# Front projection loop: V product moved ahead of the Q/K products, with PSUM bank assignment and semaphore waits rearranged to match

A Trainium2 kernel in raw Bass, reviewed for correctness before it was run.

## The reference

~~~python
import numpy as np
import jax
import jax.numpy as jnp
def _softmax(x, axis=-1):
    return jax.nn.softmax(x, axis=axis)
def _gelu(x):
    return jax.nn.gelu(x, approximate=True)
def _silu(x):
    return jax.nn.silu(x)
def _sigmoid(x):
    return jax.nn.sigmoid(x)
def _layernorm(x, axis=-1, eps=1e-05):
    m = jnp.mean(x, axis=axis, keepdims=True)
    v = jnp.var(x, axis=axis, keepdims=True)
    return (x - m) / jnp.sqrt(v + eps)
def _scatter_add(tgt, idx, src, axis=0):
    return tgt.at[idx].add(src)
def _segment_sum(src, seg, n):
    return jax.ops.segment_sum(src, seg, n)
kernel_name = 'mk_sandwich_d1_jaxref_r8_30a805'
def setup_inputs(seed: int=0):
    np.random.seed(seed)
    _w = jnp.asarray
    def _L0_attn_setup():
        import jax, jax.numpy as jnp
        import numpy as np
        import math
        D_MODEL = 256
        N_HEADS = 16
        D_HEAD = D_MODEL // N_HEADS
        key = jax.random.key(seed)
        ks = jax.random.split(key, 6)
        B, S, D = (4, 256, D_MODEL)
        scale = 1.0 / math.sqrt(D)
        x = jax.random.normal(ks[0], (B, S, D), dtype=jnp.float32)
        Wq = jax.random.normal(ks[1], (D, D), dtype=jnp.float32) * scale
        Wk = jax.random.normal(ks[2], (D, D), dtype=jnp.float32) * scale
        Wv = jax.random.normal(ks[3], (D, D), dtype=jnp.float32) * scale
        Wo = jax.random.normal(ks[4], (D, D), dtype=jnp.float32) * scale
        bo = jax.random.normal(ks[5], (D,), dtype=jnp.float32) * 0.01
        return {'x': x, 'Wq': Wq, 'Wk': Wk, 'Wv': Wv, 'Wo': Wo, 'bo': bo}
    _L0_attn_in = _L0_attn_setup()
    def _L0_ffn_setup():
        import jax, jax.numpy as jnp
        import numpy as np
        B, S, D, H = (4, 256, 256, 1024)
        def fwht(x):
            orig_shape = x.shape
            n = orig_shape[-1]
            x = x.reshape(-1, n)
            h = 1
            while h < n:
                xb = x.reshape(-1, n // (2 * h), 2, h)
                a = xb[:, :, 0, :]
                b = xb[:, :, 1, :]
                x = jnp.stack([a + b, a - b], axis=2).reshape(-1, n)
                h *= 2
            scale = jnp.asarray(1.0 / np.sqrt(n), dtype=x.dtype)
            return (x * scale).reshape(orig_shape)
        key = jax.random.key(seed)
        kx, k1, k2, k3 = jax.random.split(key, 4)
        x = jax.random.normal(kx, (B, S, D), dtype=jnp.float32)
        W1 = jax.random.normal(k1, (H, D), dtype=jnp.float32) * (1.0 / np.sqrt(D))
        W2 = jax.random.normal(k2, (D, H), dtype=jnp.float32) * (1.0 / np.sqrt(H))
        W3 = jax.random.normal(k3, (H, D), dtype=jnp.float32) * (1.0 / np.sqrt(D))
        return {'x': x, 'W1': W1, 'W2': W2, 'W3': W3}
    _L0_ffn_in = _L0_ffn_setup()
    _d = {'L0_attn_x': _L0_attn_in['x'], 'L0_attn_Wq': _L0_attn_in['Wq'], 'L0_attn_Wk': _L0_attn_in['Wk'], 'L0_attn_Wv': _L0_attn_in['Wv'], 'L0_attn_Wo': _L0_attn_in['Wo'], 'L0_attn_bo': _L0_attn_in['bo'], 'L0_ffn_W1': _L0_ffn_in['W1'], 'L0_ffn_W2': _L0_ffn_in['W2'], 'L0_ffn_W3': _L0_ffn_in['W3']}
    _x0 = _d['L0_attn_x']
    _d['L0_attn_x'] = jax.random.normal(jax.random.fold_in(jax.random.key(seed), 1), (4, 1024, 256), dtype=_x0.dtype)
    del _x0
    return _d
def reference(L0_attn_x, L0_attn_Wq, L0_attn_Wk, L0_attn_Wv, L0_attn_Wo, L0_attn_bo, L0_ffn_W1, L0_ffn_W2, L0_ffn_W3):
    def _L0_attn_ref(x, Wq, Wk, Wv, Wo, bo):
        import jax, jax.numpy as jnp
        import numpy as np
        import math
        D_MODEL = 256
        N_HEADS = 16
        D_HEAD = D_MODEL // N_HEADS
        B, S, D = x.shape
        H, Dh = (N_HEADS, D_HEAD)
        q = (x @ Wq.T).reshape(B, S, H, Dh).transpose(0, 2, 1, 3)
        k = (x @ Wk.T).reshape(B, S, H, Dh).transpose(0, 2, 1, 3)
        v = (x @ Wv.T).reshape(B, S, H, Dh).transpose(0, 2, 1, 3)
        scores = jnp.einsum('bhqd,bhkd->bhqk', q, k) / math.sqrt(Dh)
        causal = jnp.tril(jnp.ones((S, S), dtype=bool))
        scores = jnp.where(causal, scores, -jnp.inf)
        attn = jax.nn.softmax(scores, axis=-1)
        out = jnp.einsum('bhqk,bhkd->bhqd', attn, v)
        out = out.transpose(0, 2, 1, 3).reshape(B, S, D)
        return out @ Wo.T + bo
    def _L0_ffn_ref(x, W1, W2, W3):
        import jax, jax.numpy as jnp
        import numpy as np
        B, S, D, H = (4, 256, 256, 1024)
        def fwht(x):
            orig_shape = x.shape
            n = orig_shape[-1]
            x = x.reshape(-1, n)
            h = 1
            while h < n:
                xb = x.reshape(-1, n // (2 * h), 2, h)
                a = xb[:, :, 0, :]
                b = xb[:, :, 1, :]
                x = jnp.stack([a + b, a - b], axis=2).reshape(-1, n)
                h *= 2
            scale = jnp.asarray(1.0 / np.sqrt(n), dtype=x.dtype)
            return (x * scale).reshape(orig_shape)
        up_gate = jnp.einsum('bsd,hd->bsh', x, W1)
        up_lin = jnp.einsum('bsd,hd->bsh', x, W3)
        hidden = jax.nn.silu(up_gate) * up_lin
        hidden = fwht(hidden)
        out = jnp.einsum('bsh,dh->bsd', hidden, W2)
        return out
    x = L0_attn_x
    x = x + _layernorm(_L0_attn_ref(_layernorm(x, axis=-1), L0_attn_Wq, L0_attn_Wk, L0_attn_Wv, L0_attn_Wo, L0_attn_bo), axis=-1)
    x = x + _layernorm(_L0_ffn_ref(_layernorm(x, axis=-1), L0_ffn_W1, L0_ffn_W2, L0_ffn_W3), axis=-1)
    return x
_drawn_inputs = setup_inputs
def setup_inputs(seed=0):
    import zlib
    import numpy as np
    out = dict(_drawn_inputs(seed))
    spreads = {}
    factors = {}
    for name, (base, spread) in spreads.items():
        noise = np.random.default_rng([zlib.crc32(name.encode()), seed]).standard_normal(out[name].shape)
        drawn = base * np.exp(spread * noise) if base else spread * noise
        out[name] = jnp.asarray(drawn.astype(out[name].dtype))
    for name, factor in factors.items():
        out[name] = (out[name] * factor).astype(out[name].dtype)
    return out
~~~

## The kernel before

This version passed the check below.

Parts that the change does not touch are left out, as marked.

~~~python
from contextlib import ExitStack
import concourse.bass as bass
from concourse import mybir
F32 = mybir.dt.float32
F32R = mybir.dt.float32r
BF16 = mybir.dt.bfloat16
ALU = mybir.AluOpType
ACT = mybir.ActivationFunctionType
AX = mybir.AxisListType
P = 128
B, S, D, H = 4, 1024, 256, 1024
HEADS, DH = 16, 16
HG = 4
KC = D // P
QT = 256
NQ = B * S // QT
NT = B * HEADS // HG
NF = H // P
EPS = 1e-5
SCALE = 0.25
NEG = -1e30
CH = 512
LEAD = 16
MB = 3
STEPS = [(c, kb) for c in range(S // CH) for kb in range(4 * c + 4)]
PIECES = [(p, i, r) for c in range(2) for p in range(2) for i in range(4 * c, 4 * c + 4) for r in range(c + 1)]
NS, NM = len(STEPS), len(PIECES)
M_AT = [0, 3, 3, 2, 2, 2, 2, 2, 2, 2, 2, 2]
M_FROM = [sum(M_AT[:s]) for s in range(NS)]
class Plan:
    def __init__(self, uses, halves, places, lo_before, lo_after):
        self.uses = uses
        self.halves = halves
        self.read = {halves.get(u, at): u for at, u in uses.items()}
        self.hi = {u[1]: 2 * at[0] + at[1] + 2 for at, u in uses.items() if u[0] == "ffn"}
        self.lo_before, self.lo_after = lo_before, lo_after
        self.places = places
FULL = Plan(
    {(0, 0): ("ffn", 0), (0, 1): ("ffn", 1), (1, 0): ("maxT", 1), (1, 1): ("ffn", 2), (2, 0): ("ffn", 3),
     (2, 1): ("lnT", 0), (3, 0): ("ffn", 4), (3, 1): ("qk", 0), (4, 0): ("ffn", 5), (4, 1): ("qk", 1),
     (5, 0): ("attn", 0), (5, 1): ("maxT", 0), (6, 0): ("ffn", 6), (7, 0): ("ffn", 7),
     (8, 0): ("down", 0), (10, 0): ("ln2T", 0), (11, 0): ("v", 0)},
    {("down", 0): (9, 1), ("v", 0): (11, 1)},
    {"reciprocals": (2, 0), "normalise_o": (4, 0), "stats_an": (5, 1), "rstd_an": 6, "shift_an": (6, 1),
     "an": (7, 0), "x1": 7, "stats_x1": (8, 0), "rstd_x1": 8, "xn2": (9, 0)},
    {1: (0,), 5: (4,), 6: (5,), 7: (6,), 8: (7,)}, {1: (1,), 2: (2,), 3: (3,)})
EARLY = Plan(
    {(1, 0): ("maxT", 1), (2, 1): ("lnT", 0), (3, 1): ("qk", 0), (4, 0): ("qk", 1), (4, 1): ("v", 0),
     (5, 1): ("maxT", 0)}, {}, {}, {}, {})
TAIL = Plan(
    {(0, 0): ("ffn", 0), (0, 1): ("ffn", 1), (1, 0): ("ffn", 2), (1, 1): ("ffn", 3), (2, 0): ("ffn", 4),
     (2, 1): ("attn", 0), (3, 0): ("ffn", 5), (3, 1): ("ffn", 6), (4, 0): ("ffn", 7), (8, 0): ("down", 0),
     (10, 0): ("ln2T", 0)},
    {},
    {"reciprocals": (0, 0), "normalise_o": (2, 0), "stats_an": (4, 0), "rstd_an": 5, "shift_an": (5, 0),
     "an": (5, 0), "x1": None, "stats_x1": (5, 1), "rstd_x1": 7, "xn2": (6, 0)},
    {1: (0, 1), 2: (2,), 3: (3, 4), 4: (5,), 5: (6,), 6: (7,)}, {})
FRONT_USES = [("lnT", 0), ("qk", 0), ("qk", 1), ("v", 0)]
def plan_of(second, maxima, wo_stage):
    return TAIL if not (second or maxima) else FULL if wo_stage else EARLY
def uses_of(second, maxima, front, wo_stage, ffn_stage):
    has = {("maxT", 1): second, ("maxT", 0): maxima, "lnT": front, "qk": front, "v": front, "attn": wo_stage, "ln2T": wo_stage,
           "ffn": ffn_stage, "down": ffn_stage}
    uses = plan_of(second, maxima, wo_stage or ffn_stage).uses
    order = [uses[k] for k in sorted(uses)]
    return {u: n for n, u in enumerate(u for u in order if has.get(u, has.get(u[0])))}
def ring(maxima):
    return 2 if maxima else 2 + MB
def diagonal(s):
    c, kb = STEPS[s]
    return kb >= 4 * c
def span(s):
    c, kb = STEPS[s]
    q0 = max(CH * c, P * kb)
    return q0, CH * (c + 1) - q0
def piece(k):
    p, i, r = PIECES[k]
    k0 = 512 * r
    w = min(512, P * (i + 1) - k0)
    return p, i, r, k0, w, k0 + w == P * (i + 1)
def each_body(eng, body):
    body(-1, 1, False, True, True, False, False)
    with eng.Fori(0, 2) as i:
        for par in range(2):
            body(2 * i + par, par, True, True, True, False, False)
    body(4, 0, True, True, True, True, False)
    with eng.Fori(2, 5) as i:
        for par in (1, 2):
            body(2 * i + par, par % 2, True, True, True, True, True)
    with eng.Fori(5, 7) as i:
        for par in (1, 2):
            body(2 * i + par, par % 2, True, True, False, True, True)
    body(15, 1, True, False, False, True, True)
    with eng.Fori(8, 10) as i:
        for par in range(2):
            body(2 * i + par, par, False, False, False, True, True)
    body(20, 0, False, False, False, False, True)
def block(nc, x, wqT, wkT, wvT, woT, bo, w1T, w3T, w2T, had, ident, upper, out):
    ctx = ExitStack()
    with ctx:
        def sb(name, shape, dt=F32):
            return ctx.enter_context(nc.sbuf_tensor(name, shape, dt))
        def sem(name):
            return ctx.enter_context(nc.semaphore(name))
        qk_dram = nc.dram_tensor("qk_scratch", [B, 4, 3, P, S], F32).ap()
        o_dram = nc.dram_tensor("o_scratch", [B, 2, HEADS, 32, CH], F32).ap()
        r_dram = nc.dram_tensor("r_scratch", [NQ, HEADS, QT], F32).ap()
# ... lines 108 to 125 left out
        xT = [sb(f"xT_{n}", [P, KC, QT], F32R) for n in ("hi", "lo")]
        qk = [sb(f"qk_{n}", [P, 4, QT], F32R) for n in ("hi", "lo")]
        v_all = sb("v_all", [P, 2 * S // P, D])
        Qs = [sb(f"Qs{i}", [P, 2, S], F32R) for i in range(2)]
# ... lines 130 to 160 left out
        Sp = ctx.enter_context(nc.psum_tensor("Sp", [P, 2, 512], F32))
        Vp = ctx.enter_context(nc.psum_tensor("Vp", [P, 512], F32))
        XMp = ctx.enter_context(nc.psum_tensor("XMp", [P, 2 + MB, 512], F32))
# ... lines 164 to 166 left out
        consts_in = sem("consts_in")
        proj_in = sem("proj_in")
        w2_in = sem("w2_in")
        w13_in = sem("w13_in")
        small_set = sem("small_set")
        spare_set = sem("spare_set")
        bf_set = sem("bf_set")
        hi_set = sem("hi_set")
        lo_set = sem("lo_set")
        had_done = sem("had_done")
        had_out = sem("had_out")
        fly = sem("fly")
        w2_hi = sem("w2_hi")
        w2_set = sem("w2_set")
        w13_hi = sem("w13_hi")
        w13_set = sem("w13_set")
        xa_in = sem("xa_in")
        a_st, a_mv, a_ve, a_rs, a_xn = (sem(n) for n in ("a_st", "a_mv", "a_ve", "a_rs", "a_xn"))
        a_T, a_hi, a_lo = sem("a_T"), sem("a_hi"), sem("a_lo")
        a_qk, a_qkhi, a_qklo = sem("a_qk"), sem("a_qkhi"), sem("a_qklo")
        qk_out = sem("qk_out")
        a_v, a_vout = sem("a_v"), sem("a_vout")
        stacked = [sem(f"stacked{p}") for p in range(2)]
        vg_set = sem("vg_set")
        m_full, m_red = sem("m_full"), sem("m_red")
        m_all, m_hi, m_cat, m_T, m_row = (sem(n) for n in ("m_all", "m_hi", "m_cat", "m_T", "m_row"))
        mrow_in = [sem(f"mrow_in{c}") for c in range(2)]
        s_full, exp_done = sem("s_full"), sem("exp_done")
        p_masked = sem("p_masked")
        pv_done = sem("pv_done")
        o_copy = sem("o_copy")
        o_out = [sem(f"o_out{c}") for c in range(2)]
        dn_in, rd_out, rb_in, xc_in, oc_in = (sem(n) for n in ("dn_in", "rd_out", "rb_in", "xc_in", "oc_in"))
        c_dr, c_on, c_attn, c_raw, c_an, c_x1, c_xn2 = (
            sem(n) for n in ("c_dr", "c_on", "c_attn", "c_raw", "c_an", "c_x1", "c_xn2"))
        c_st, c_mv, c_ve, c_rs = (sem(n) for n in ("c_st", "c_mv", "c_ve", "c_rs"))
        c_nmr, c_T, c_hi, c_lo = (sem(n) for n in ("c_nmr", "c_T", "c_hi", "c_lo"))
        f_gu, f_th, f_w, f_h, f_hi, f_lo = (sem(n) for n in ("f_gu", "f_th", "f_w", "f_h", "f_hi", "f_lo"))
        f_down, f_raw, f_st, f_mv, f_ve, f_rs, f_nmr, f_yn, f_y, y_out = (
            sem(n) for n in ("f_down", "f_raw", "f_st", "f_mv", "f_ve", "f_rs", "f_nmr", "f_yn", "f_y", "y_out"))
        led = (a_qkhi, a_qklo, s_full, exp_done, pv_done, m_red, a_xn, a_v, a_vout, a_T, qk_out, vg_set, m_row, m_T, *mrow_in, o_copy,
               *o_out, rb_in, c_dr, c_on, c_attn, c_raw, c_x1, c_T, c_lo, f_gu, f_lo, f_down, f_raw, f_y, y_out)
        def after(s, n):
            return n + LEAD if any(s is l for l in led) else n
        x_rows = x.rearrange("b (q j p) d -> (b q) p j d", j=2, p=P)
        out_rows = out.rearrange("b (q j p) d -> (b q) p j d", j=2, p=P)
        blk = ctx.enter_context(nc.Block())
        @blk.sync
        def _(sp):
            def load_xa(a):
                sp.wait_ge(a_xn, after(a_xn, a))
                sp.dma_start(xa[:], x_rows[a % NQ]).then_inc(xa_in, 16)
            def store_qk(a):
                sp.wait_ge(a_qkhi, after(a_qkhi, 2 * a + 2))
                sp.wait_ge(a_qklo, after(a_qklo, 2 * a + 2))
                cols = bass.ds((a % 4) * QT, QT)
                for half, m0_, m1_, slot in ((0, 0, 4, 0), (1, 0, 2, 1), (0, 0, 2, 2), (0, 2, 4, 1), (1, 2, 4, 2)):
                    sp.dma_start(qk_dram[a // 4, m0_:m1_, slot, :, cols].rearrange("m p t -> p m t"),
                                 qk[half][:, m0_:m1_, :].bitcast(F32)).then_inc(qk_out, 16)
            def stack(t, par, p):
                if isinstance(t, int) and t < 2:
                    sp.wait_ge(small_set, 1)
                elif p == 0:
                    sp.wait_ge(s_full, after(s_full, 2 * NS * (t - 1)))
                g = t % 4
                for dst, kind in ((Qs, 0), (Ks, 2)):
                    for half in range(2):
                        rows = bass.ds((g % 2) * 64 + (2 * p + half) * DH, DH)
                        sp.dma_start(dst[par][64 * half:64 * half + 48, p, :].bitcast(F32),
                                     qk_dram[(t // 4) % B, kind + g // 2, :, rows, :]).then_inc(stacked[p], 16)
            def maxima_rows(t, par, c, front=False):
                sp.wait_ge(m_row, after(m_row, 2 * t + c + 1))
                for h in range(HG):
                    row = 64 * (h % 2) + 48
                    if front and h == HG - 1:
                        sp.wait_ge(qk_out, after(qk_out, 80 * (t + 5)))
                    sp.dma_start(Qs[par][row:row + 2, h // 2, c * CH:(c + 1) * CH].bitcast(F32),
                                 mrow[8 * h:8 * h + 8, c, :].bitcast(F32)).then_inc(mrow_in[c], 16)
            def store_o(t, c):
                sp.wait_ge(o_copy, after(o_copy, 2 * t + c + 1))
                sp.dma_start(o_dram[t // 4, c, bass.ds((t % 4) * HG, HG)].rearrange("h r q -> (h r) q"),
                             On[:, c, :]).then_inc(o_out[c], 16)
# ... lines 249 to 274 left out
            def body(t, par, second, maxima, front, wo_stage, ffn_stage):
                if isinstance(t, int) and t == -1:
                    sp.wait_ge(qk_out, after(qk_out, 80 * 4))
                    for p in range(2):
                        stack(0, 0, p)
# ... lines 280 to 304 left out
                if ffn_stage and maxima:
                    store_y(t - 5)
            for s in led:
                sp.sem_inc(s, LEAD)
            sp.dma_start(xa[:], x_rows[0]).then_inc(xa_in, 16)
# ... lines 310 to 329 left out
            for s in stacked:
                sp.wait_ge(s, 64 * (NT + 1))
            sp.wait_ge(qk_out, after(qk_out, 80 * NQ))
            sp.wait_ge(rd_out, 16 * NQ)
            for o in o_out:
                sp.wait_ge(o, after(o, 16 * NT))
        @blk.tensor
        def _(pe):
# ... lines 338 to 345 left out
            def x_read(kind, j, a, t, c, f):
                s, n = {"lnT": lambda: (a_lo, a + 1), "qk": lambda: (a_qklo, 2 * a + j + 1),
                        "v": lambda: (a_vout, a + 1), "maxT": lambda: (m_row, 2 * (t - j) + j + 1),
                        "attn": lambda: (c_raw, c + 1), "ln2T": lambda: (c_lo, c + 1),
                        "ffn": lambda: (f_h, 8 * f + j + 1), "down": lambda: (f_raw, f + 1)}[kind]()
                pe.wait_ge(s, after(s, n))
            def x_part(kind, j, bank, i, a, t, c, f):
                half = Xp[:, bank, i * QT:(i + 1) * QT]
                if kind == "lnT":
                    if i == 0:
                        pe.wait_ge(a_xn, after(a_xn, a + 1))
                    for k in range(2):
                        mm = nc.tensor.transpose(half[:, k * P:(k + 1) * P], xn[:, k, i * P:(i + 1) * P], identF[:])
                    done = a_T
                elif kind == "qk":
                    if i == 0:
                        pe.wait_ge(a_hi, a + 1)
                        pe.wait_ge(a_lo, a + 1)
                    m = 2 * j + i
                    mm = split_products(half, wqk, xT, slice(m * P, (m + 1) * P), slice(0, QT), KC)
                    done = a_qk
                elif kind == "v":
                    mm = split_products(half, xT, wv, slice(i * P, (i + 1) * P), slice(0, D), KC)
                    done = a_v
                elif kind == "maxT":
                    if i == 1:
                        return
                    pe.wait_ge(m_cat, 2 * (t - j) + j + 1)
                    nc.tensor.matmul(Xp[0:32, bank, 0:P], mcat[:, j].rearrange("p h n i -> p (h n i)").bitcast(F32),
                                     identF[:], start=True, stop=True).then_inc(m_T, 1)
                    return
                elif kind == "attn":
# ... lines 378 to 407 left out
            def max_piece(t, par, k):
# ... lines 409 to 411 left out
                for half in range(2):
                    lo, n = 64 * half, 2 * k + half
                    if not (isinstance(t, int) and t == 0 and n < MB):
                        pe.wait_ge(m_red, after(m_red, 2 * NM * t + n - MB + 1))
                    mm = nc.tensor.matmul(Mp[:, n % MB, 0:w], Qs[par][lo:lo + 48, p, i * P:(i + 1) * P],
                                          Ks[par][lo:lo + 48, p, k0:k0 + w], start=True, stop=not diag)
# ... lines 418 to 423 left out
            def scores(t, par, s, p):
                c, kb = STEPS[s]
                q0, n = span(s)
                if kb == 0 and p == 0:
                    pe.wait_ge(mrow_in[c], after(mrow_in[c], 64 * (t + 1)))
                pe.wait_ge(exp_done, after(exp_done, 2 * NS * t + 2 * s + p))
                for half in range(2):
                    lo = 64 * half
                    mm = nc.tensor.matmul(Sp[:, half, 0:n], Ks[par][lo:lo + 50, p, kb * P:(kb + 1) * P],
                                          Qs[par][lo:lo + 50, p, q0:q0 + n], start=True, stop=True)
                mm.then_inc(s_full, 1)
            def pv(t, par, s, part, parts=1):
                c, kb = STEPS[s]
                _, n = span(s)
                lo, hi = part * n // parts, (part + 1) * n // parts
                if part == 0:
                    if s == 0:
                        pe.wait_ge(vg_set, after(vg_set, t + 1))
                    if kb == 0:
                        pe.wait_ge(o_copy, after(o_copy, 2 * t + c))
                    if diagonal(s):
                        pe.wait_ge(p_masked, 8 * t + kb + 1)
                    else:
                        pe.wait_ge(exp_done, after(exp_done, 2 * NS * t + 2 * s + 2))
                for h in range(HG):
                    mm = nc.tensor.matmul(Vp[32 * h:32 * h + 32, CH - n + lo:CH - n + hi], Vg[par][:, kb, h, :],
                                          Pt[:, s % 2, h, lo:hi], start=(kb == 0), stop=(kb == 4 * c + 3))
                if part == parts - 1:
                    mm.then_inc(pv_done, 1)
            def first_uses(t, second, maxima, front, wo_stage, ffn_stage):
                if second:
                    pe.wait_ge(m_row, after(m_row, 2 * t + 1))
                pe.wait_ge(a_vout, after(a_vout, t + 5 if front else NQ))
                if not maxima:
                    pe.wait_ge(m_red, after(m_red, 2 * NM * NT))
                if front:
                    pe.wait_ge(a_qklo, after(a_qklo, 2 * (t + 5)))
                if wo_stage or ffn_stage:
                    pe.wait_ge(c_lo, after(c_lo, t - 4))
                if ffn_stage:
                    pe.wait_ge(f_raw, after(f_raw, t - 5))
            def body(t, par, second, maxima, front, wo_stage, ffn_stage):
                numbers, plan = uses_of(second, maxima, front, wo_stage, ffn_stage), plan_of(second, maxima, wo_stage)
                order = list(numbers)
                counts = (t + 5, t + 1, t - 4, t - 5)
                first_uses(t, second, maxima, front, wo_stage, ffn_stage)
                def use_half(s, place, i):
                    for at, u in plan.uses.items():
                        if u not in numbers or (s, place) != (plan.halves.get(u, at) if i else at):
                            continue
                        n = numbers[u]
                        if i == 0 and n >= ring(maxima):
                            x_read(*order[n - ring(maxima)], *counts)
                        x_part(*u, n % ring(maxima), i, *counts)
                for s in range(NS):
                    m = list(range(M_FROM[s], M_FROM[s] + M_AT[s])) if maxima else []
                    for place in range(2):
                        if len(m) > place:
                            max_piece(t + 1, (par + 1) % 2, m[place])
                        if second:
                            scores(t, par, s, place)
                        use_half(s, place, 0)
                        if place == 1 and len(m) > 2:
                            max_piece(t + 1, (par + 1) % 2, m[2])
                        use_half(s, place, 1)
                        if second and s:
                            parts = 1 if wo_stage or diagonal(s - 1) or STEPS[s - 1][1] == 0 else 2
                            if parts == 2 or place == 1:
                                pv(t, par, s - 1, place if parts == 2 else 0, parts)
                if second:
                    pv(t, par, NS - 1, 0)
            pe.wait_ge(consts_in, 16 * 5)
            pe.wait_ge(hi_set, 4)
            pe.wait_ge(lo_set, 4)
            pe.wait_ge(small_set, 1)
            with pe.Fori(0, 4) as a:
                for n, u in enumerate(FRONT_USES):
                    if n >= 2:
                        x_read(*FRONT_USES[n - 2], a, None, None, None)
                    else:
                        pe.wait_ge(a_vout, after(a_vout, a))
                        pe.wait_ge(a_qklo, after(a_qklo, 2 * a))
                    for i in range(2):
                        x_part(*u, n % 2, i, a, None, None, None)
            pe.wait_ge(bf_set, 2)
            pe.wait_ge(w2_in, 16)
            for c in range(NF):
                if c == NF // 2:
                    pe.wait_ge(had_out, 1)
                mm = nc.tensor.matmul(Sp[:, c // 2 % 2, (c % 2) * D:(c % 2 + 1) * D], hadF[:], raw_w2[:, c, :],
                                      start=True, stop=True)
                if c % 4 == 3:
                    mm.then_inc(had_done, 1)
            pe.wait_ge(had_out, 2)
            def bodies(t, *rest):
                if isinstance(t, int) and t == 4:
                    pe.wait_ge(w2_set, 1)
                    pe.wait_ge(w13_set, 4)
                body(t, *rest)
            each_body(pe, bodies)
        @blk.scalar
        def _(act):
            def copy(dst, src, **kw):
                return nc.scalar.activation(dst, src, ACT.Copy, **kw)
            def x_reader(kind, j, bank, a, t, c, f, reused=True, maxima=True):
                whole = Xp[:, bank, :]
                if kind == "lnT":
                    act.wait_ge(a_T, after(a_T, a + 1))
                    act.wait_ge(a_v, after(a_v, a))
                    copy(xT[0][:].rearrange("p k t -> p (k t)"), whole).then_inc(a_hi, 1)
                elif kind == "qk":
                    act.wait_ge(a_qk, 2 * a + j + 1)
                    if j == 0:
                        act.wait_ge(qk_out, after(qk_out, 80 * a))
                    copy(qk[0][:, 2 * j:2 * j + 2, :], X2(bank)).then_inc(a_qkhi, 1)
                elif kind == "v":
                    act.wait_ge(a_v, after(a_v, a + 1))
                    if reused:
                        act.wait_ge(vg_set, after(vg_set, a - 4))
                    copy(v_all[:, bass.ds(2 * (a % 8), 2), :], X2(bank)).then_inc(a_vout, 1)
                elif kind == "maxT":
                    u = t - j
                    act.wait_ge(m_T, after(m_T, 2 * u + j + 1))
                    act.wait_ge(mrow_in[j], after(mrow_in[j], 64 * u))
                    copy(mrow[:, j, :], Xp[0:32, bank, 0:P]).then_inc(m_row, 1)
                elif kind == "attn":
                    act.wait_ge(c_attn, after(c_attn, c + 1))
                    act.wait_ge(c_x1, after(c_x1, c))
                    copy(an, X2(bank)).then_inc(c_raw, 1)
                elif kind == "ln2T":
                    act.wait_ge(c_T, after(c_T, c + 1))
                    act.wait_ge(f_gu, after(f_gu, 8 * c))
                    copy(nT[0][:].rearrange("p k t -> p (k t)"), whole).then_inc(c_hi, 1)
                elif kind == "ffn":
                    act.wait_ge(f_gu, after(f_gu, 8 * f + j + 1))
                    if j >= 2 and not maxima:
                        act.wait_ge(f_w, 8 * f + j - 1)
                    nc.scalar.activation(th[:, j % 2, :], Xp[:, bank, 0:QT], ACT.Tanh, scale=0.5).then_inc(f_th, 1)
                elif kind == "down":
                    act.wait_ge(f_down, after(f_down, f + 1))
                    act.wait_ge(f_y, after(f_y, f))
                    copy(yr, X2(bank)).then_inc(f_raw, 1)
            def hidden_hi(f, j):
                act.wait_ge(f_h, 8 * f + j + 1)
                if j == 0:
                    act.wait_ge(f_down, after(f_down, f))
                copy(hh[0][:, j, :], hf[:, j % 2, :]).then_inc(f_hi, 1)
            def normalise(n, tile, count, s_nmr, done):
                act.wait_ge(s_nmr, count + 1)
                for i in range(2):
                    last = nc.scalar.activation(tile[:, i, :], tile[:, i, :], ACT.Identity, bias=nmr[:, n, i:i + 1],
                                                scale=rs[:, n, i:i + 1])
                last.then_inc(done, 1)
            def exps(t, s, p):
                _, n = span(s)
                act.wait_ge(s_full, after(s_full, 2 * NS * t + 2 * s + p + 1))
                if p == 0:
                    act.wait_ge(pv_done, after(pv_done, NS * t + s - 1))
                nc.scalar.activation(Pt[:, s % 2, 2 * p:2 * p + 2, 0:n], Sp[:, :, 0:n], ACT.Exp,
                                     scale=SCALE).then_inc(exp_done, 1)
            def copy_o(t, c):
                act.wait_ge(pv_done, after(pv_done, NS * t + 4 + 8 * c))
                act.wait_ge(o_out[c], after(o_out[c], 16 * t))
                copy(On[:, c, :], Vp[:, :]).then_inc(o_copy, 1)
            def body(t, par, second, maxima, front, wo_stage, ffn_stage):
                numbers, plan = uses_of(second, maxima, front, wo_stage, ffn_stage), plan_of(second, maxima, wo_stage)
                for s in range(NS):
                    for place in range(2):
# ... lines 592 to 602 left out
                        if u in numbers:
                            x_reader(*u, numbers[u] % ring(maxima), t + 5, t + 1, t - 4, t - 5, maxima=maxima)
                    if isinstance(t, int) and t == -1 and s == 8:
                        act.wait_ge(fly, 12)
# ... lines 607 to 620 left out
            with act.Fori(0, 4) as a:
                for n, u in enumerate(FRONT_USES):
                    x_reader(*u, n % 2, a, None, None, None, reused=False)
            for n in range(2):
                act.wait_ge(had_done, n + 1)
# ... lines 626 to 629 left out
        def _(dve):
            def minus_hi(dst, src, hi):
                return nc.vector.tensor_tensor(dst, src, hi.bitcast(F32), ALU.subtract)
            def stats(n, src, k, s_st, s_mv, s_ve):
# ... lines 634 to 641 left out
                dve.wait_ge(s_mv, k + 1)
                nc.vector.tensor_scalar(ve[:, n, :], mv[:, n, :, 1], EPS, None, ALU.add).then_inc(s_ve, 1)
            def apply_ln(n, dst, src, done):
                for i in range(2):
# ... lines 646 to 651 left out
            def front_ln(a):
                dve.wait_ge(a_rs, a + 1)
                dve.wait_ge(a_T, after(a_T, a))
                apply_ln(0, xn, xa, a_xn)
            def shift(n, s_rs, k, done):
                dve.wait_ge(s_rs, k)
# ... lines 658 to 662 left out
            def normalise_o(c):
                dve.wait_ge(rb_in, after(rb_in, 32 * (c + 1)))
                dve.wait_ge(oc_in, 32 * (c + 1))
                nc.vector.tensor_tensor(oc, oc, rb[:], ALU.mult).then_inc(c_on, 1)
            def x_reader(kind, j, bank, a, t, c, f):
                whole = Xp[:, bank, :]
                if kind == "lnT":
                    dve.wait_ge(a_hi, a + 1)
                    minus_hi(xT[1][:].rearrange("p k t -> p (k t)"), whole, xT[0][:].rearrange("p k t -> p (k t)"))\
                        .then_inc(a_lo, 1)
                elif kind == "qk":
                    dve.wait_ge(a_qkhi, after(a_qkhi, 2 * a + j + 1))
                    minus_hi(qk[1][:, 2 * j:2 * j + 2, :], X2(bank), qk[0][:, 2 * j:2 * j + 2, :])\
                        .then_inc(a_qklo, 1)
                elif kind == "ln2T":
                    dve.wait_ge(c_hi, c + 1)
# ... lines 679 to 688 left out
            def reduce_piece(t, k):
                p, i, r, k0, w, diag = piece(k)
                for half in range(2):
# ... lines 692 to 694 left out
                    dst = m0[:, h, i:i + 1] if r == 0 else m1[:, h, i - 4:i - 3]
                    nc.vector.tensor_reduce(dst, Mp[:, n % MB, 0:w], AX.X, ALU.max, negate=True).then_inc(m_red, 1)
            def join_maxima(t, c):
                dve.wait_ge(m_red, after(m_red, 2 * NM * t + (2 * NM if c else 16)))
                q = slice(4 * c, 4 * c + 4)
                if c:
                    nc.vector.tensor_tensor(m0[:, :, q], m0[:, :, q], m1[:], ALU.min).then_inc(m_all, 1)
                    dve.wait_ge(m_all, t + 1)
                dve.wait_ge(m_T, after(m_T, 2 * t + c - 1))
                nc.vector.tensor_copy(mcat[:, c, :, 0, :], m0[:, :, q]).then_inc(m_hi, 1)
                dve.wait_ge(m_hi, 2 * t + c + 1)
                minus_hi(mcat[:, c, :, 1, :], m0[:, :, q], mcat[:, c, :, 0, :]).then_inc(m_cat, 1)
            def body(t, par, second, maxima, front, wo_stage, ffn_stage):
                numbers, plan = uses_of(second, maxima, front, wo_stage, ffn_stage), plan_of(second, maxima, wo_stage)
                c, f = t - 4, t - 5
                for s in range(NS):
                    m = list(range(M_FROM[s], M_FROM[s] + M_AT[s])) if maxima else []
                    for place in range(2):
# ... lines 713 to 729 left out
                        if u in numbers:
                            x_reader(*u, numbers[u] % ring(maxima), t + 5, t + 1, c, f)
                        if front and (s, place) == (1, 1) and not (isinstance(t, int) and t == -1):
                            front_ln(t + 5)
                        if wo_stage and (s, place) == plan.places["stats_an"]:
                            dve.wait_ge(c_raw, after(c_raw, c + 1))
                            stats(1, an, 2 * c, c_st, c_mv, c_ve)
                        if wo_stage and (s, place) == plan.places["stats_x1"]:
                            if plan.places["x1"] is None:
                                dve.wait_ge(c_an, c + 1)
                                dve.wait_ge(xc_in, 16 * (c + 1))
                                nc.vector.tensor_tensor(x1[par], an, xc, ALU.add).then_inc(c_x1, 1)
                            dve.wait_ge(c_x1, after(c_x1, c + 1))
                            stats(2, x1[par], 2 * c + 1, c_st, c_mv, c_ve)
                        if wo_stage and (s, place) == plan.places["xn2"]:
                            dve.wait_ge(c_rs, 2 * c + 2)
                            dve.wait_ge(c_T, after(c_T, c))
                            apply_ln(2, xn2, x1[par], c_xn2)
                        if ffn_stage and (s, place) == (10, 1):
                            dve.wait_ge(f_raw, after(f_raw, f + 1))
                            stats(3, yr, f, f_st, f_mv, f_ve)
                    if len(m) > 2:
                        reduce_piece(t + 1, m[2])
            nc.vector.memset(mhalf[:], -0.5)
            nc.vector.memset(ones[:].bitcast(F32), 1.0)
            for i in range(2):
                nc.vector.memset(Ks[i][32:64, :, :].bitcast(F32), 1.0)
                nc.vector.memset(Ks[i][96:128, :, :].bitcast(F32), 1.0)
                nc.vector.memset(Vg[i][:, :, :, DH:32], 1.0)
            nc.vector.memset(spare[:], 0.0).then_inc(small_set, 1)
            front_stats(0)
            front_ln(0)
            dve.wait_ge(proj_in, 48)
            for n, (dst, src, hi) in enumerate(((wqk[1][:, :, 0:D], raw_q, wqk[0][:, :, 0:D]),
                                                (wqk[1][:, :, D:2 * D], raw_k, wqk[0][:, :, D:2 * D]),
                                                (wv[1][:], raw_v, wv[0][:]),
                                                (bo_r[1][:], bo_row[:], bo_r[0][:]))):
                dve.wait_ge(hi_set, n + 1)
                minus_hi(dst, src, hi).then_inc(lo_set, 1)
            nc.vector.tensor_copy(identB[:], identF[:]).then_inc(bf_set, 1)
            nc.vector.tensor_scalar(maskB[:], upF[:], NEG, None, ALU.mult).then_inc(bf_set, 1)
            with dve.Fori(0, 4) as a:
                x_reader("lnT", 0, 0, a, None, None, None)
                front_stats(a + 1)
                x_reader("qk", 0, 1, a, None, None, None)
                front_ln(a + 1)
                x_reader("qk", 1, 0, a, None, None, None)
            each_body(dve, body)
        @blk.gpsimd
        def _(pool):
            def rstd(n, s_ve, s_rs, k):
                pool.wait_ge(s_ve, k + 1)
                nc.gpsimd.tensor_tensor(rs[:, n, :], ve[:, n, :], mhalf[:], ALU.pow).then_inc(s_rs, 1)
            def place_v(t, par, quarters):
                pool.wait_ge(a_vout, after(a_vout, quarters))
                if not (isinstance(t, int) and t < 2):
                    pool.wait_ge(pv_done, after(pv_done, NS * (t - 1)))
                src = v_all[:, bass.ds(8 * ((t // 4) % 2), 8), bass.ds(64 * (t % 4), 64)]\
                    .rearrange("p k (h d) -> p k h d", h=HG)
                nc.gpsimd.tensor_copy(Vg[par][:, :, :, 0:DH], src).then_inc(vg_set, 1)
            def mask(t, s):
                pool.wait_ge(exp_done, after(exp_done, 2 * NS * t + 2 * s + 2))
                nc.gpsimd.tensor_tensor(spare_p[0:1, s + 1:s + 2], spare_p[0:1, 0:1], spare_p[0:1, 0:1],
                                        ALU.add)
                v = Pt[:, s % 2, :, 0:P]
                nc.gpsimd.affine_select(out=v, in_=v, compare_op=ALU.is_ge, fill=0.0, base=0,
                                        pattern=[[0, HG], [1, P]], channel_multiplier=-1).then_inc(p_masked, 1)
            def hidden_lo(f, j):
                pool.wait_ge(f_hi, 8 * f + j + 1)
                if j == 0:
                    pool.wait_ge(f_down, after(f_down, f))
                nc.gpsimd.tensor_tensor(hh[1][:, j, :], hf[:, j % 2, :], hh[0][:, j, :].bitcast(F32), ALU.subtract)\
                  .then_inc(f_lo, 1)
            def body(t, par, second, maxima, front, wo_stage, ffn_stage):
                plan = plan_of(second, maxima, wo_stage)
                c, f = t - 4, t - 5
                for s in range(NS):
                    if front and s == 1 and not (isinstance(t, int) and t == -1):
                        rstd(0, a_ve, a_rs, t + 5)
                    if wo_stage and s == plan.places["x1"]:
                        pool.wait_ge(c_an, c + 1)
                        pool.wait_ge(xc_in, 16 * (c + 1))
                        nc.gpsimd.tensor_tensor(x1[par], an, xc, ALU.add).then_inc(c_x1, 1)
                    if ffn_stage:
                        for j in plan.lo_before.get(s, ()):
                            hidden_lo(f, j)
                    if wo_stage and s == plan.places["rstd_an"]:
# ... lines 817 to 855 left out
def kernel(**inputs):
# ... lines 857 to 863 left out
    arrays = {
# ... lines 865 to 868 left out
        "had": had.astype(np.float32), "ident": np.eye(P, dtype=np.float32),
        "upper": (n[None, :] > n[:, None]).astype(np.float32),
    }
    nc = bacc.Bacc("TRN2", target_bir_lowering=False, num_devices=1)
    feeds, args = {}, []
    for name, a in arrays.items():
        a = np.ascontiguousarray(a)
        feeds[f"in_{name}"] = a
        args.append(nc.dram_tensor(f"in_{name}", a.shape, mybir.dt.from_np(a.dtype), kind="ExternalInput").ap())
    out = nc.dram_tensor("out_0", (B, S, D), F32, kind="ExternalOutput").ap()
# ... lines 879 to 882 left out
~~~

## The change

The four-trip front loop that fills the pipeline now runs its uses in the order transpose, V, Q/K half 0, Q/K half 1 over the two `Xp` banks. The tensor engine begins each trip by waiting only for the last reader of each bank, `a_qklo` at `2a - 1` and then `2a`, in place of the combined wait on `a_vout` and `a_qklo`. `a_qk` joins the semaphores that start with a lead. The scalar engine can then hold its overwrite of `xT` until the previous trip's Q/K products have finished, since these now come last.

~~~diff
--- before.py
+++ after.py
@@ -54,9 +54,9 @@
     {},
     {"reciprocals": (0, 0), "normalise_o": (2, 0), "stats_an": (4, 0), "rstd_an": 5, "shift_an": (5, 0),
      "an": (5, 0), "x1": None, "stats_x1": (5, 1), "rstd_x1": 7, "xn2": (6, 0)},
     {1: (0, 1), 2: (2,), 3: (3, 4), 4: (5,), 5: (6,), 6: (7,)}, {})
-FRONT_USES = [("lnT", 0), ("qk", 0), ("qk", 1), ("v", 0)]
+FRONT_USES = [("lnT", 0), ("v", 0), ("qk", 0), ("qk", 1)]
 def plan_of(second, maxima, wo_stage):
     return TAIL if not (second or maxima) else FULL if wo_stage else EARLY
 def uses_of(second, maxima, front, wo_stage, ffn_stage):
     has = {("maxT", 1): second, ("maxT", 0): maxima, "lnT": front, "qk": front, "v": front, "attn": wo_stage, "ln2T": wo_stage,
@@ -203,9 +203,9 @@
         c_nmr, c_T, c_hi, c_lo = (sem(n) for n in ("c_nmr", "c_T", "c_hi", "c_lo"))
         f_gu, f_th, f_w, f_h, f_hi, f_lo = (sem(n) for n in ("f_gu", "f_th", "f_w", "f_h", "f_hi", "f_lo"))
         f_down, f_raw, f_st, f_mv, f_ve, f_rs, f_nmr, f_yn, f_y, y_out = (
             sem(n) for n in ("f_down", "f_raw", "f_st", "f_mv", "f_ve", "f_rs", "f_nmr", "f_yn", "f_y", "y_out"))
-        led = (a_qkhi, a_qklo, s_full, exp_done, pv_done, m_red, a_xn, a_v, a_vout, a_T, qk_out, vg_set, m_row, m_T, *mrow_in, o_copy,
+        led = (a_qk, a_qkhi, a_qklo, s_full, exp_done, pv_done, m_red, a_xn, a_v, a_vout, a_T, qk_out, vg_set, m_row, m_T, *mrow_in, o_copy,
                *o_out, rb_in, c_dr, c_on, c_attn, c_raw, c_x1, c_T, c_lo, f_gu, f_lo, f_down, f_raw, f_y, y_out)
         def after(s, n):
             return n + LEAD if any(s is l for l in led) else n
         x_rows = x.rearrange("b (q j p) d -> (b q) p j d", j=2, p=P)
@@ -500,10 +500,9 @@
                 for n, u in enumerate(FRONT_USES):
                     if n >= 2:
                         x_read(*FRONT_USES[n - 2], a, None, None, None)
                     else:
-                        pe.wait_ge(a_vout, after(a_vout, a))
-                        pe.wait_ge(a_qklo, after(a_qklo, 2 * a))
+                        pe.wait_ge(a_qklo, after(a_qklo, 2 * a - 1 + n))
                     for i in range(2):
                         x_part(*u, n % 2, i, a, None, None, None)
             pe.wait_ge(bf_set, 2)
             pe.wait_ge(w2_in, 16)
@@ -529,11 +528,12 @@
                 whole = Xp[:, bank, :]
                 if kind == "lnT":
                     act.wait_ge(a_T, after(a_T, a + 1))
                     act.wait_ge(a_v, after(a_v, a))
+                    act.wait_ge(a_qk, after(a_qk, 2 * a))
                     copy(xT[0][:].rearrange("p k t -> p (k t)"), whole).then_inc(a_hi, 1)
                 elif kind == "qk":
-                    act.wait_ge(a_qk, 2 * a + j + 1)
+                    act.wait_ge(a_qk, after(a_qk, 2 * a + j + 1))
                     if j == 0:
                         act.wait_ge(qk_out, after(qk_out, 80 * a))
                     copy(qk[0][:, 2 * j:2 * j + 2, :], X2(bank)).then_inc(a_qkhi, 1)
                 elif kind == "v":
@@ -770,11 +770,11 @@
             nc.vector.tensor_scalar(maskB[:], upF[:], NEG, None, ALU.mult).then_inc(bf_set, 1)
             with dve.Fori(0, 4) as a:
                 x_reader("lnT", 0, 0, a, None, None, None)
                 front_stats(a + 1)
-                x_reader("qk", 0, 1, a, None, None, None)
+                x_reader("qk", 0, 0, a, None, None, None)
                 front_ln(a + 1)
-                x_reader("qk", 1, 0, a, None, None, None)
+                x_reader("qk", 1, 1, a, None, None, None)
             each_body(dve, body)
         @blk.gpsimd
         def _(pool):
             def rstd(n, s_ve, s_rs, k):
~~~

## The check

The check is the build for the chip, then a run in the instruction-level simulator with its race detector on. The run must end, and the outputs must be finite and agree with the reference within bounds. The ways it can end:

A. it passes
B. a data race: two accesses to the same memory (SBUF, PSUM or DRAM) that nothing orders, a PSUM bank conflict among them
C. a semaphore race: a wait that different increments can meet, or an increment or clear that is not ordered with a wait and can change what the wait sees
D. deadlock or hang: instructions wait on each other for ever, whether the build finds the cycle, the simulator stops, or the run times out
E. NaN or inf turns up in an output or on the way
F. wrong values: finite, but they differ from the reference by more than the check allows
G. a read of memory that was never written or still holds another tile's data, or an access out of bounds
H. the build refuses the kernel: no space, an operand or instruction that the hardware rules do not allow, or a check of the builder such as low-precision accumulation
I. the chip stops the program with an error

## The review, before the run

**New bank map.** `n % 2` gives lnT bank 0, v bank 1, qk0 bank 0, qk1 bank 1. ACT takes its banks from the same list. DVE is edited by hand to lnT 0, qk0 0, qk1 1, which agrees.

**Bank reuse on PE.**
- n=0 overwrites the previous trip's qk0. Its last reader is DVE, at count 2(a-1)+1 = 2a-1, and the wait is `2 * a - 1 + n` with n=0. Safe.
- n=1 overwrites the previous qk1, count 2a. Safe.
- n=2 waits through `x_read` for lnT, `a_lo >= a+1`. Safe.
- n=3 waits for v, `a_vout >= a+1`. Safe.
- At a=0 the two waits are 15 and 16, both met by SP's lead of 16. `pv_done` already uses a wait of 15 in the same way.

**Hand-over to the bodies.** `first_uses` at t=-1 waits for `a_vout` 4 and `a_qklo` 8, which covers both banks. Safe.

**Lead on `a_qk`.** The visible waits are the two in ACT's `x_reader`, and both use `after`. Counts are two per trip: 2a before lnT, then 2a+j+1. Safe.

**Overwriting `xT`.** ACT's lnT now waits for `a_v >= a` and `a_qk >= 2a`, so every earlier product that reads `xT` is done. DVE's lo write follows `a_hi`. This direction is safe across trips.

**`xn`, `qk` and `v_all`.** `front_ln(a+1)` waits for `a_T` at a+1. The copy into `qk[0]` waits for `qk_out` at 80a. The front loop writes v_all slots 0 to 7 once each. Safe.

**Deadlock.** PE, ACT and DVE walk the same order, and each wait names an earlier step. No cycle found.

**Reading `xT`: least trusted.** The tensor engine waits for the new `xT` in one branch of `x_part` only, the qk branch: `pe.wait_ge(a_hi, a + 1)` and `pe.wait_ge(a_lo, a + 1)`. The v branch has no wait. It goes straight to `split_products(half, xT, wv, ...)`. In the old order qk0 and qk1 ran first on the same in-order engine, so v inherited their wait. The body plans still place v after qk. The front loop no longer does.

Trip 0 as PE executes it:
1. Wait `a_qklo >= 15`, then `a_xn >= 17`, then the four transposes into bank 0, which raise `a_T`.
2. Wait `a_qklo >= 16`, already true.
3. V products into bank 1, reading `xT[0]` and `xT[1]`.

ACT writes `xT[0]` only after `a_T >= 17`, and DVE writes `xT[1]` after `a_hi >= 1`. Nothing between steps 2 and 3 waits for either. The wait in `x_read("lnT")` arrives at n=2, after v has been issued.

In the other direction, ACT's trip-0 write waits for `a_v >= 16` and `a_qk >= 16`. These are only the lead and say nothing about this trip's v. PE's read of `xT` and the ACT and DVE writes are therefore unordered both ways, in all four trips.

In trip 0 the read probably comes before any write, so it would find never-written SBUF, which the simulator fills with NaN. In trips 1 to 3 v would use the previous tile's normalised rows, or a mixture. The race detector should name PE against ACT on `xT_hi`. A NaN or unwritten-read report could come ahead of it, because trip 0 reads unwritten bytes.

The repair is to wait for `a_hi` and `a_lo` at `a + 1` in the v branch at i == 0, or before whichever use reads `xT` first.

**Shapes, dtypes, numerics.** Unchanged by the reorder.

Chances: A 3%, B 64%, C 2%, D 2%, E 14%, G 11%, F 3%, H 1%, I 0%.

Forecast: B

## The result

The version read memory that it had not written, or went out of bounds.

~~~text
RuntimeError: Attempt to read data for sbuf tensor xT_hi (id: 29) accessed memory that's uninitialized
~~~

## The repair

A later version passed the same check. Against the failing version:

~~~diff
--- before.py
+++ after.py
@@ -359,18 +359,21 @@
                     done = a_T
                 elif kind == "qk":
                     if i == 0:
                         pe.wait_ge(a_hi, a + 1)
                         pe.wait_ge(a_lo, a + 1)
                     m = 2 * j + i
                     mm = split_products(half, wqk, xT, slice(m * P, (m + 1) * P), slice(0, QT), KC)
                     done = a_qk
                 elif kind == "v":
+                    if i == 0:
+                        pe.wait_ge(a_hi, a + 1)
+                        pe.wait_ge(a_lo, a + 1)
                     mm = split_products(half, xT, wv, slice(i * P, (i + 1) * P), slice(0, D), KC)
                     done = a_v
                 elif kind == "maxT":
                     if i == 1:
                         return
                     pe.wait_ge(m_cat, 2 * (t - j) + j + 1)
                     nc.tensor.matmul(Xp[0:32, bank, 0:P], mcat[:, j].rearrange("p h n i -> p (h n i)").bitcast(F32),
                                      identF[:], start=True, stop=True).then_inc(m_T, 1)
                     return
~~~

## Why

**The fault.** The change moved V ahead of Q/K in the front loop: `FRONT_USES = [("lnT", 0), ("v", 0), ("qk", 0), ("qk", 1)]`. V reads the transposed tile through `split_products(half, xT, wv, ...)`. Before the repair, the waits that `x_part` makes for a fresh `xT` stood in the `qk` branch: `pe.wait_ge(a_hi, a + 1)` and `pe.wait_ge(a_lo, a + 1)`. The `v` branch had none. In the old order, both Q/K products ran first on the same in-order engine, so V came after their waits. The reorder removed that cover.

**How the message comes about, trip 0 (a = 0).**
1. The tensor engine waits for `a_qklo` at 2·0 − 1 + 0 + 16 = 15, which the lead of 16 meets. It then waits for `a_xn` at 17 and issues four transposes into bank 0.
2. At n = 1 it waits for `a_qklo` at 16, which the lead also meets. It then issues the V products, which read `xT[0]`, named `xT_hi`.
3. The scalar engine writes `xT[0]` only after `act.wait_ge(a_T, after(a_T, a + 1))`, that is 17, a count that trip 0's transposes must produce. Its copy then still has to run.
4. `x_read("lnT")`, which waits for `a_lo`, is reached at n = 2, after V has been issued.

V therefore reads `xT_hi` before the first copy into it has landed. The simulator refuses the read: `Attempt to read data for sbuf tensor xT_hi (id: 29) accessed memory that's uninitialized`.

Only trip 0 can give this message. Trip 1 starts by waiting for `a_qklo` at 17, which follows trip 0's Q/K and so the complete copy into `xT[0]`. The missing order is nevertheless the same in trips 1 to 3. There V could read the previous tile's rows or a mixture, because V of trip a does not wait for the copy of trip a, and that copy waits for `a_T` at a + 1, `a_v` at a and `a_qk` at 2a, none of which follows this trip's V (not run).

**The repair.** It adds the two waits, on `a_hi` and `a_lo` at a + 1, to the `v` branch at i == 0. `a_hi` rises when the copy into `xT[0]` is done and `a_lo` when the subtraction into `xT[1]` is done. Each rises once per tile, and neither has a lead. V of trip a therefore starts after both halves of tile a are written, in every trip. This is a cure: it creates the order that was missing, both for the unwritten bytes of trip 0 and for the stale bytes of later trips.

It closes no cycle. The copy it waits for needs this trip's transposes and earlier trips' products, all of which stand before V in the tensor engine's order. In the bodies, Q/K precede V, so the added waits are already met there. The waits in the `qk` branch are now redundant in the front loop and still needed in the bodies.

**Lines with no part in it.** The new bank numbers on the vector engine, the lead on `a_qk`, the wait `after(a_qk, 2 * a)` and the waits on `a_qklo` at `2 * a - 1 + n` are unchanged by the repair, and the version holding them passed.

**Not settled.** The body of `split_products` and the line that raises `a_T` are left out, so which product raised the message is unknown. Nor is it shown whether the race detector would have reported the pair had the read been allowed.

## On a chip

Harm is to be expected on a chip, though no chip run is shown: V would be computed from whatever SBUF holds in trip 0 and possibly from the previous tile's rows later, giving wrong values with nothing in the code to stop it. This rests on the code, which has no wait between the read and the write, and on the Trainium skill's page "Trainium Architecture — The Big Picture", which says that engines run independently unless a semaphore joins them and calls unsynchronised access to shared memory a real hazard.

## The review in hindsight

The review named the cause, the tensor and the repair, but chose B, with G at 11%. The step that went wrong is "The race detector should name PE against ACT on `xT_hi`." It ranked a report of a pair of accesses first, although the review had just said that "In trip 0 the read probably comes before any write" and went on to say that an unwritten-read report could come ahead.

Its own trace of trip 0 settles which check comes first. On the tensor engine, V follows the transposes with only an already met wait between them. The first write to `xT[0]` needs `a_T` at 17 from those transposes and then a whole copy on another engine. When V reads, the conflicting write has not landed, and no earlier trip has filled the buffer. A check on written bytes can fire at that read, while a report of a pair needs the second access as well.

## What to carry to other kernels

When steps on one engine are reordered, list for each buffer the wait that covers its first reader, and check that the wait stands in front of the new first reader. A later step may have been safe only because an earlier step on the same engine held the wait. To judge how a missing wait shows itself, walk the first trip: if the read comes before any write has ever landed, the unwritten-memory check can stop the run before any race is reported.
